# A change to a kernel

A Trainium2 kernel in raw Bass. Each change is traced through the code before it is run; then its result is given, and at the end why.

## The inputs

The reference program's inputs, by name, type and shape:

~~~text
x: float32 [1, 384, 384, 128]
L0_conv_norm_a: float32 [128]
L0_conv_norm_b: float32 [128]
L0_conv_Wl: float32 [128, 128]
L0_conv_bl: float32 [128]
L0_conv_Wr: float32 [128, 128]
L0_conv_br: float32 [128]
L0_conv_Wlg: float32 [128, 128]
L0_conv_blg: float32 [128]
L0_conv_Wrg: float32 [128, 128]
L0_conv_brg: float32 [128]
L0_conv_Wog: float32 [128, 128]
L0_conv_bog: float32 [128]
L0_conv_on_a: float32 [128]
L0_conv_on_b: float32 [128]
L0_conv_Wo: float32 [128, 128]
L0_conv_bo: float32 [128]
L0_ffn_gate_w: float32 [64, 128]
L0_ffn_gate_b: float32 [64]
L0_ffn_weight1: float32 [64, 129, 512]
L0_ffn_weight2: float32 [64, 513, 128]
~~~

## The kernel

This version passes the check below. Parts that the changes do not touch are left out, as marked.

~~~python
import math
from contextlib import ExitStack
import numpy as np
import concourse.bass as bass
from concourse import mybir
FP32 = mybir.dt.float32
BF16 = mybir.dt.bfloat16
F32R = mybir.dt.float32r
U32 = mybir.dt.uint32
I32 = mybir.dt.int32
ALU = mybir.AluOpType
ACT = mybir.ActivationFunctionType
AXX = mybir.AxisListType.X
P = 128
CHUNK = 512
TILES = CHUNK // P
CENTRED = 5
TOP = 8
PARTS = 3
P_BITS = 7
TILE_BITS = 3
STEP_BITS = P_BITS + TILE_BITS
EPS_CONV_IN = 1e-6
EPS = 1e-5
def shifted(i, b, k):
    return i + (b + k) // 2, (b + k) % 2
def in_range(i, b, k, steps):
    return not isinstance(i, int) or 0 <= 2 * i + b + k < steps
def mark(per_step, step, k):
    return per_step * (step + 2) + k
def chunk_mark(per_chunk, chunk, k):
    return per_chunk * (chunk + 4) + k
def settle(engine, tick):
    engine.sem_inc(tick, 1)
def pairs(engine, steps, body, drain=0, cuts=(), lead=2):
    first, last = lead, steps // 2 - 2
    for i in range(first):
        body(i)
    edges = [first + (last - first) * n // (len(cuts) + 1) for n in range(len(cuts) + 2)]
    for n in range(len(cuts) + 1):
        if edges[n] < edges[n + 1]:
            with engine.Fori(edges[n], edges[n + 1]) as i:
                body(i)
        if n < len(cuts):
            cuts[n]()
    for i in range(last, steps // 2 + drain):
        body(i)
def quads(engine, steps, body, drain=0):
    last = steps // 4 - 1
    body(0)
    with engine.Fori(1, last) as j:
        body(j)
    for j in range(last, steps // 4 + drain):
        body(j)
def shifted4(j, r, k):
    return j + (r + k) // 4, (r + k) % 4
def in_range4(j, r, k, steps):
    return not isinstance(j, int) or 0 <= 4 * j + r + k < steps
def halves_of(j, r):
    return 2 * j + r // 2, r % 2
def build(nc, x, norm_a, norm_b, Wl, bl, Wr, br, Wlg, blg, Wrg, brg, Wog, bog, on_a, on_b, Wo, bo,
          gate_w, gate_b, weight1, weight2, out):
    STEPS, DIM = x.shape[0], x.shape[3]
    EXPERTS, _, HIDDEN = weight1.shape
    TOKENS = STEPS * 2 * CHUNK
    GRID = math.isqrt(TOKENS)
    assert GRID * GRID == TOKENS
    NT = GRID // P
    HC = HIDDEN // P
    PICKS = TOP * EXPERTS
    GROUPS = PICKS // P
    BAND = 32
    BANDS = P // BAND
    SIDE = EXPERTS // BANDS
    WGROUP = 2 * BANDS
    WLOADS = EXPERTS // WGROUP
    KR = 2 * PARTS * PARTS
    out_rows = out.rearrange("s p t d -> (s p t) d")
    left_d = nc.dram_tensor("left_d", (DIM, TOKENS), FP32, kind="Internal").ap()
    right_d = nc.dram_tensor("right_d", (DIM, TOKENS), FP32, kind="Internal").ap()
    gate_d = nc.dram_tensor("gate_d", (DIM, TOKENS), FP32, kind="Internal").ap()
    mixed_d = nc.dram_tensor("mixed_d", (DIM, TOKENS), FP32, kind="Internal").ap()
    stat_d = nc.dram_tensor("stat_d", (2 * PARTS, TOKENS), BF16, kind="Internal").ap()
    picks_d = nc.dram_tensor("picks_d", (TOP, EXPERTS), FP32, kind="Internal").ap()
    with ExitStack() as ctx:
        def sb(name, shape, dt=FP32):
            return ctx.enter_context(nc.sbuf_tensor(name, shape, dt))
        def sem(name):
            return ctx.enter_context(nc.semaphore(name))
# ... lines 90 to 92 left out
        def carve(pattern, **dims):
            size = int(np.prod(list(dims.values())))
            view = arena[:, used[0]:used[0] + size].rearrange(f"p ({pattern}) -> p {pattern}", **dims)
            used[0] += size
            return view
# ... lines 98 to 118 left out
        w2_in_w1 = arena[:, :].rearrange("p (j g c n) -> p j g c n", j=SIDE, g=BANDS, c=HC)
        late_arena = arena[:, W1_WORDS - 8 * CHUNK:].rearrange("p (k b h n) -> p k b h n", k=2, b=2, h=2)
        gated = late_arena[:, 0]
        summed = late_arena[:, 1].rearrange("p b h (c d) -> p b h c d", c=TILES)
        with ExitStack() as stage1_ctx:
            def early(name, shape, dt=FP32):
                return stage1_ctx.enter_context(nc.sbuf_tensor(name, shape, dt))
# ... lines 126 to 128 left out
        HI, LO = range(2)
        with ExitStack() as stage2_ctx:
            lr_parts = [stage2_ctx.enter_context(nc.sbuf_tensor(f"{name}_parts", [P, 2, 2, NT, GRID], F32R))
                        for name in ("left", "right")]
        LEFT, RIGHT = range(2)
        work = sb("work", [P, 2 * WGROUP * HIDDEN])
        tail_used = [WGROUP * HIDDEN]
        def tail(size):
            tail_used[0] += size
            assert tail_used[0] <= 2 * WGROUP * HIDDEN
            return work[:, tail_used[0] - size:tail_used[0]]
        wv = work[:, :].rearrange("p (k b h n) -> p k b h n", k=4, b=2, h=2)
        ot, gt = wv[:, 0], wv[:, 1]
        xs = wv[:, 2].rearrange("p b h (c d) -> p b h c d", c=TILES)
# ... lines 143 to 147 left out
        CANDS = STEPS * TOP
        WINDOWS = SIDE * BAND
# ... lines 150 to 159 left out
        A_COL, B_COL, BLG, BL, BRG, BR, BOG, ONA = range(8)
# ... lines 161 to 169 left out
        bn = sb("bn", [P, 2, TILES, 2, 3])
        mv = sb("mv", [P, GROUPS, 2])
        MEAN, SQUARES = 1, 2
        def mean_of(b, t):
            return bn[:, b, t // 2, t % 2, MEAN:MEAN + 1]
        def over_tiles(v):
            return v.rearrange("p (q t) -> p q t", t=2)
        def two_tiles(v):
            return v.rearrange("p t d -> p d t")
        def six(v):
            return v.rearrange("p t k -> p (t k)")
        vv = sb("vv", [P, 2, 2 * TILES])
        rs = sb("rs", [P, 2, 2 * TILES])
        mhalf = sb("mhalf", [P, 2 * TILES])
        rcol = sb("rcol", [P, 2, 2 * TILES])
        mx = sb("mx", [P, 2, TOP])
        ix = sb("ix", [P, 2, TOP], U32)
        negmax = sb("negmax", [P, 2, 1])
        gsum = sb("gsum", [EXPERTS, 1])
        half_off = sb("half_off", [P, 1])
# ... lines 190 to 196 left out
        both = sb("both", [EXPERTS, 2, 2 * TOP])
# ... lines 198 to 210 left out
        earlier = tail(2 * PICKS - P)
# ... lines 212 to 222 left out
        def windows(words):
            return words.rearrange("p (g w) -> p g w", g=BANDS)
        def diagonal(w):
            return w[:, :, 0:(SIDE - 1) * (BAND + 1) + 1:BAND + 1]
# ... lines 227 to 236 left out
        banks = ctx.enter_context(nc.psum_tensor("banks", [P, 8, CHUNK], FP32))
        ps = [banks[:, n] for n in range(8)]
        HT_BANK = (3, 4, 6, 7)
# ... lines 240 to 247 left out
        s_dve = sem("s_dve")
        s_tick_dve = sem("s_tick_dve")
        s_tick_sp = sem("s_tick_sp")
        s_tick_pool = sem("s_tick_pool")
        s_xin = [sem(f"s_xin{b}") for b in range(2)]
        s_bn = sem("s_bn")
        s_var = sem("s_var")
        s_rstd = sem("s_rstd")
# ... lines 256 to 280 left out
        s_rtc = sem("s_rtc")
        s_oin = [sem(f"s_oin{b}") for b in range(2)]
        s_x3 = [sem(f"s_x3{b}") for b in range(2)]
        s_sin = [sem(f"s_sin{r}") for r in range(4)]
        s_rc = sem("s_rc")
        s_c3 = sem("s_c3")
        s_w3 = sem("s_w3")
        s_g3 = sem("s_g3")
        s_z3 = sem("s_z3")
        s_r3 = sem("s_r3")
        s_zr = sem("s_zr")
        s_ra = sem("s_ra")
        s_v3 = sem("s_v3")
        s_n3 = sem("s_n3")
        s_y3 = sem("s_y3")
        s_t3 = sem("s_t3")
        s_p3 = sem("s_p3")
        s_l3 = sem("s_l3")
        s_m3 = sem("s_m3")
        s_k3 = sem("s_k3")
        s_e3 = sem("s_e3")
        s_q3 = sem("s_q3")
        s_ost = [sem(f"s_ost{b}") for b in range(2)]
        s_w1 = sem("s_w1")
        s_w2 = [sem(f"s_w2{n}") for n in range(WLOADS)]
# ... lines 306 to 333 left out
        def by_channel(t, h=None):
            return t.rearrange("c (s n) -> c s n", n=2 * CHUNK)
# ... lines 336 to 343 left out
        N_CONST = 5 + 1 + 8 + 1
        N_CONST2 = 2 + BANDS
        N_EXACT = 3 * PARTS
        N_FIRST = 3
# ... lines 348 to 350 left out
        def _(sp):
            def load_x(i, b):
                sp.wait_ge(s_xhat, mark(1, 2 * i + b - 2, 1))
                sp.wait_ge(s_xhp, mark(1, 2 * i + b - 2, 1))
                sp.dma_start(xin[:, b], x[2 * i + b]).then_inc(s_xin[b], 16)
            load_x(0, 0)
            load_x(0, 1)
            for n, w in enumerate((Wlg, Wl, Wrg, Wr, Wog)):
                sp.dma_start(wcat[:, n, :], w).then_inc(s_const, 16)
            sp.dma_start(wo_sb[:, :], Wo).then_inc(s_const, 16)
            for n, v in enumerate((norm_a, norm_b, blg, bl, brg, br, bog, on_a)):
                sp.dma_start(cols[:, n:n + 1], v.rearrange("(p o) -> p o", o=1)).then_inc(s_const, 16)
            sp.dma_start(gate_nat[:, :], gate_w).then_inc(s_const, 16)
            load_x(1, 0)
            load_x(1, 1)
            def stage1(i):
                for b in range(2):
                    s = 2 * i + b
                    if in_range(i, b, 4, STEPS):
                        load_x(*shifted(i, b, 4))
                    sp.wait_ge(s_prod, mark(4, s, 3))
                    sp.dma_start(left_w[:, s, :], left_sb[:, b]).then_inc(s_lst[b], 16)
                    sp.wait_ge(s_prod, mark(4, s, 4))
                    sp.dma_start(right_w[:, s, :], right_sb[:, b]).then_inc(s_rst[b], 16)
                    sp.wait_ge(s_sig, mark(6, s, 6))
                    sp.dma_start(gate_w_d[:, s, :], gate_sb[:, b]).then_inc(s_gst[b], 16)
# ... lines 377 to 380 left out
            def load_channel(i, b):
                sp.wait_ge(s_lo2, mark(2, 2 * i + b - 2, 2))
                sp.dma_start(rch[:, b], right_r[2 * i + b]).then_inc(s_right[b], 16)
                sp.dma_start(lch[:, b], left_r[2 * i + b]).then_inc(s_left[b], 16)
            def stage2(i):
                for b in range(2):
                    if in_range(i, b, 2, DIM):
                        load_channel(*shifted(i, b, 2))
                    if in_range(i, b, -1, DIM):
                        store_mixed(*shifted(i, b, -1))
            def store_mixed(i, b):
                sp.wait_ge(s_ev, mark(2, 2 * i + b, 1))
                sp.dma_start(mixed_w[2 * i + b], mix[:, b]).then_inc(s_mst[b], 16)
# ... lines 394 to 399 left out
            def load_mixed(i, b):
                s = 2 * i + b
                sp.wait_ge(s_g3, mark(2, s - 2, 2))
                sp.dma_start(ot[:, b], mixed_r[s]).then_inc(s_oin[b], 16)
                sp.dma_start(gt[:, b], gate_r[s]).then_inc(s_oin[b], 16)
            def load_parts(j, r):
                s = 4 * j + r
                if not isinstance(j, int) or j > 0:
                    sp.wait_ge(s_z3, mark(2, s - 4, 2))
                settle(sp, s_tick_sp)
                sp.dma_start(statrow[0:KR, r], stat_r[s].broadcast_to([PARTS, 2 * PARTS, 2 * CHUNK])).then_inc(s_sin[r], 16)
            def load_x3(i, b):
                sp.dma_start(wv[:, 2, b].rearrange("p h (c d) -> p (h c) d", c=TILES), x[2 * i + b]).then_inc(s_x3[b], 16)
            def store_result(i, b):
                s = 2 * i + b
                sp.wait_ge(s_r3, mark(1, s, 1))
                sp.wait_ge(s_ra, mark(1, s, 1))
                settle(sp, s_tick_sp)
                sp.dma_start(out[s], late_arena[:, 1, b].rearrange("p h (c d) -> p (h c) d", c=TILES)).then_inc(s_ost[b], 16)
            def stage3(j):
                for r in range(4):
                    if in_range4(j, r, 3, STEPS):
                        load_parts(*shifted4(j, r, 3))
                    if in_range4(j, r, 2, STEPS):
                        load_mixed(*halves_of(*shifted4(j, r, 2)))
                    if in_range4(j, r, -1, STEPS):
                        store_result(*halves_of(*shifted4(j, r, -1)))
                    if in_range4(j, r, 1, STEPS):
                        load_x3(*halves_of(*shifted4(j, r, 1)))
            load_mixed(0, 0)
# ... lines 430 to 434 left out
            for g in range(BANDS):
                sp.dma_start(b2_row[BAND * g:BAND * g + SIDE, :], weight2[SIDE * g:SIDE * (g + 1), HIDDEN, :]).then_inc(s_const2, 16)
            for half in range(2):
                sp.wait_ge(s_split, half + 1)
                for q in range(PARTS * half, PARTS * (half + 1)):
                    sp.dma_start(stat_w[q], split[:, q]).then_inc(s_stst, 16)
            sp.wait_ge(s_stst, 16 * 2 * PARTS)
# ... lines 442 to 445 left out
            def load_w2(n):
                for j in range(2):
                    dst = w2_in_work[:, j] if n < 1 else w2_in_w1[:, 2 * n - 2 + j]
                    sp.dma_start(dst.rearrange("p g c n -> p g (c n)"), w2_view[2 * n + j]).then_inc(s_w2[n], 16)
# ... lines 450 to 474 left out
        def _(pool):
            made = [0]
            def alone(instruction):
                made[0] += 1
                instruction.then_inc(s_pool0, 1)
                pool.wait_ge(s_pool0, made[0])
# ... lines 481 to 484 left out
            def rstd(i, b):
                pool.wait_ge(s_var, mark(1, 2 * i + b, 1))
                nc.gpsimd.tensor_tensor(rs[:, b], vv[:, b], mhalf[:, 0:2 * TILES], ALU.pow).then_inc(s_rstd, 1)
            def centre_rest(i, b):
                pool.wait_ge(s_rstd, mark(1, 2 * i + b, 1))
                pool.wait_ge(s_xt, mark(2, 2 * i + b - 2, 2))
                settle(pool, s_tick_pool)
                for t in range(CENTRED, 2 * TILES):
                    last = nc.gpsimd.tensor_scalar(xhat[:, b, t], xin[:, b, t], mean_of(b, t),
                                                   rs[:, b, t:t + 1], ALU.subtract, ALU.mult)
                last.then_inc(s_xhp, 1)
            def low_half(i, b, c):
                pool.wait_ge(s_xn, chunk_mark(1, 2 * (2 * i + b) + c, 1))
                nc.gpsimd.tensor_tensor(x_parts[:, LO, b, c], xn[:, b, c], x_parts[:, HI, b, c], ALU.subtract).then_inc(s_lo, 1)
            def stage1(i):
                for b in range(2):
                    if in_range(i, b, 2, STEPS):
                        centre_rest(*shifted(i, b, 2))
                    if in_range(i, b, 1, STEPS):
                        low_half(*shifted(i, b, 1), 0)
                    if in_range(i, b, 3, STEPS):
                        rstd(*shifted(i, b, 3))
                    if in_range(i, b, 1, STEPS):
                        low_half(*shifted(i, b, 1), 1)
            rstd(0, 0)
            centre_rest(0, 0)
# ... lines 511 to 541 left out
            def columns(i, b):
                s = 2 * i + b
                pool.wait_ge(s_r3, mark(1, s - 2, 1))
                pool.wait_ge(s_zr, mark(1, s - 2, 1))
                nc.gpsimd.tensor_copy(rcol[:, b], rstd_tok[:, bass.ds(s * 2 * TILES, 2 * TILES)]).then_inc(s_rc, 1)
            def gate(i, b):
                for h in range(2):
                    pool.wait_ge(s_w3, mark(2, 2 * i + b, h + 1))
                    nc.gpsimd.tensor_tensor(gated[:, b, h], gated[:, b, h], gt[:, b, h], ALU.mult).then_inc(s_g3, 1)
            def residual_rest(i, b):
                pool.wait_ge(s_x3[b], 16 * (i + 1))
                pool.wait_ge(s_zr, mark(1, 2 * i + b, 1))
                half = late_arena[:, 1, b, 1]
                nc.gpsimd.tensor_tensor(half, half, wv[:, 2, b, 1], ALU.add).then_inc(s_ra, 1)
            def negate_max(i, b):
                pool.wait_ge(s_e3, mark(1, 2 * i + b - 2, 1))
                pool.wait_ge(s_m3, mark(2, 2 * i + b, 1))
                settle(pool, s_tick_pool)
                nc.gpsimd.tensor_scalar(negmax[:, b], mx[:, b, 0:1], -1.0, 0.0, ALU.mult, ALU.add).then_inc(s_k3, 1)
            def keep(i):
                pool.wait_ge(s_m3, mark(2, 2 * i + 1, 2))
                nc.gpsimd.tensor_copy(cand[:, bass.ds(2 * i, 2), :], mx[:, :, :])
                nc.gpsimd.tensor_copy(cidx[:, bass.ds(2 * i, 2), :], ix[:, :, :]).then_inc(s_q3, 1)
            def scales(i, b):
                s = 2 * i + b
                pool.wait_ge(s_v3, mark(1, s, 1))
                pool.wait_ge(s_y3, mark(2, s - 2, 2))
                nc.gpsimd.tensor_tensor(rs[:, b], vv[:, b], mhalf[:, 0:2 * TILES], ALU.pow).then_inc(s_n3, 1)
            def stage3(i):
                for b in range(2):
                    if in_range(i, b, 1, STEPS):
                        columns(*shifted(i, b, 1))
                        gate(*shifted(i, b, 1))
                    if in_range(i, b, -4, STEPS):
                        negate_max(*shifted(i, b, -4))
                        if b:
                            keep(i - 2)
                    if in_range(i, b, -1, STEPS):
                        scales(*shifted(i, b, -1))
                    if in_range(i, b, 0, STEPS):
                        residual_rest(i, b)
            pool.wait_ge(s_rtc, NT * NT)
            columns(0, 0)
            gate(0, 0)
            pairs(pool, STEPS, stage3, drain=2)
            for b in range(2):
                pool.wait_ge(s_ost[b], 16 * (STEPS // 2))
            pool.wait_ge(s_t3, mark(2, STEPS - 1, 2))
            nc.gpsimd.memset(b1_row, 0.0).then_inc(s_clear, 1)
# ... lines 591 to 599 left out
            pool.wait_ge(s_gvar, 1)
            nc.gpsimd.tensor_tensor(rs[:, 0, 0:GROUPS], vv[:, 0, 0:GROUPS], mhalf[:, 0:GROUPS], ALU.pow).then_inc(s_gr, 1)
            pool.wait_ge(s_h1, 1)
            nc.gpsimd.memset(win2_words[0], 0.0).then_inc(s_clear, 1)
# ... lines 604 to 609 left out
        def _(act):
# ... lines 611 to 614 left out
            act.sem_inc(s_y3, 2 * 2)
            act.sem_inc(s_zr, 2)
            act.sem_inc(s_p3, 2 * 2)
            act.sem_inc(s_e3, 2)
            act.wait_ge(s_const, 16 * N_CONST)
            def scaled(i, b, c):
                n = 2 * (2 * i + b) + c
                act.wait_ge(s_xt, chunk_mark(1, n, 1))
                act.wait_ge(s_lo, chunk_mark(1, n - 4, 1))
                act.wait_ge(s_proj, chunk_mark(5, n - 4, 5))
                for dst in (xn[:, b, c], x_parts[:, HI, b, c]):
                    last = nc.scalar.activation(dst, ps[c][:, :], ACT.Identity, bias=cols[:, B_COL:B_COL + 1],
                                                scale=cols[:, A_COL:A_COL + 1])
                last.then_inc(s_xn, 1)
            def stage1(i):
                for b in range(2):
                    for c in range(2):
                        s, n = 2 * i + b, 2 * (2 * i + b) + c
                        if in_range(i, b, 1, STEPS):
                            scaled(*shifted(i, b, 1), c)
                        act.wait_ge(s_proj, chunk_mark(5, n, 1))
                        act.wait_ge(s_prod, chunk_mark(2, n - 2, 1))
# ... lines 637 to 647 left out
            def high_halves(i, b):
                act.wait_ge(s_right[b], 16 * (i + 1))
                act.wait_ge(s_mix, mark(1, 2 * i + b - 2, 1))
                nc.scalar.copy(lr_parts[RIGHT][:, HI, b], rch[:, b]).then_inc(s_hi2, 1)
                act.wait_ge(s_left[b], 16 * (i + 1))
                nc.scalar.copy(lr_parts[LEFT][:, HI, b], lch[:, b]).then_inc(s_hi2, 1)
            def stage2(i):
                for b in range(2):
                    if in_range(i, b, 1, DIM):
                        high_halves(*shifted(i, b, 1))
                    if in_range(i, b, -1, DIM):
                        evacuate(*shifted(i, b, -1))
            def evacuate(i, b):
                d = 2 * i + b
                act.wait_ge(s_mst[b], 16 * i)
                act.wait_ge(s_acc, mark(1, d - 2, 1))
                act.wait_ge(s_mix, mark(1, d, 1))
                mixed = banks[:, NT * b:NT * (b + 1), 0:GRID]
                nc.scalar.activation(mix[:, b], mixed, ACT.Copy, scale=1.0 / GRID).then_inc(s_ev, 1)
                nc.scalar.activation(mixsq[:, b], mixed, ACT.Square, scale=1.0 / GRID).then_inc(s_ev, 1)
            high_halves(0, 0)
            pairs(act, DIM, stage2, drain=1)
# ... lines 670 to 680 left out
            act.wait_ge(s_stst, 16 * 2 * PARTS)
            act.wait_ge(s_rtp, NT * NT)
            for b in range(2):
                act.wait_ge(s_mst[b], 16 * (DIM // 2))
                act.wait_ge(s_gst[b], 16 * (STEPS // 2))
                act.wait_ge(s_lst[b], 16 * (STEPS // 2))
                act.wait_ge(s_rst[b], 16 * (STEPS // 2))
            w1_view = weight1[:, 0:DIM, :].rearrange("(g j) p n -> j p g n", g=BANDS)
            def load_w1(n):
                j, first = n // 2, BANDS // 2 * (n % 2)
                some = slice(first, first + BANDS // 2)
                act.dma_start(w1_sb[:, j, some], w1_view[j, :, some]).then_inc(s_w1, 16)
            def exponentials(i, b):
                s = 2 * i + b
                act.wait_ge(s_m3, mark(2, s, 2))
                act.wait_ge(s_k3, mark(1, s, 1))
                act.wait_ge(s_e3, mark(1, s - 1, 1))
                nc.scalar.activation(expo[:, :], ps[6 + b][:, :], ACT.Exp, bias=negmax[:, b],
                                     accum_out=csum[:, bass.ds(s, 1)]).then_inc(s_e3, 1)
            def scale_rest(i, b):
                s = 2 * i + b
                act.wait_ge(s_rc, mark(1, s, 1))
                act.wait_ge(s_ost[b], 16 * i)
                act.wait_ge(s_y3, mark(2, s - 2, 2))
                act.wait_ge(s_z3, mark(2, s, 2))
                for c in range(TILES):
                    last = nc.scalar.activation(summed[:, b, 1, c], ps[3][:, c * P:(c + 1) * P], ACT.Copy,
                                                scale=rcol[:, b, TILES + c:TILES + c + 1])
                last.then_inc(s_zr, 1)
            def copy_transposed(i, b):
                s = 2 * i + b
                act.wait_ge(s_l3, mark(2, s - 2, 2))
                for h in range(2):
                    act.wait_ge(s_t3, mark(2, s, h + 1))
                    nc.scalar.copy(yt[:, b, h], ps[4 + h][:, :]).then_inc(s_p3, 1)
            def normalise(i, b):
                s = 2 * i + b
                act.wait_ge(s_n3, mark(1, s, 1))
                act.wait_ge(s_t3, mark(2, s - 2, 2))
                for h in range(2):
                    for c in range(TILES):
                        k = TILES * h + c
                        last = nc.scalar.activation(ys[:, b, h, c], summed[:, b, h, c], ACT.Copy, scale=rs[:, b, k:k + 1])
                    last.then_inc(s_y3, 1)
            def stage3(i):
                for b in range(2):
                    if in_range(i, b, 0, STEPS):
                        scale_rest(i, b)
                    if in_range(i, b, -4, STEPS):
                        exponentials(*shifted(i, b, -4))
                    if in_range(i, b, -1, STEPS):
                        normalise(*shifted(i, b, -1))
                    if in_range(i, b, -2, STEPS):
                        copy_transposed(*shifted(i, b, -2))
            cuts = [lambda n=n: load_w1(n) for n in range(4 * (WLOADS - 1))]
            pairs(act, STEPS, stage3, drain=2, cuts=cuts)
            act.wait_ge(s_z3, mark(2, STEPS - 1, 2))
            for b in range(2):
                act.wait_ge(s_ost[b], 16 * (STEPS // 2))
# ... lines 740 to 744 left out
            nc.scalar.activation(zscale[:, :], both[:, 0, 0:2 * TOP:TOP], ACT.Exp, bias=negbest[:, :]).then_inc(s_we, 1)
            nc.scalar.activation(pick[:, 1, :], best[:, :], ACT.Exp, bias=negbest[:, :]).then_inc(s_we, 1)
            act.wait_ge(s_pre, 1)
            nc.scalar.activation(hid, hid, ACT.Gelu).then_inc(s_hid, 1)
        @block.vector
        def _(dve):
            chain = [0]
            def link(instruction):
                chain[0] += 1
                instruction.then_inc(s_dve, 1)
                dve.wait_ge(s_dve, chain[0])
            for s_, n in ((s_bn, 1), (s_var, 1), (s_xhat, 1), (s_prod, 4), (s_acc, 1),
                          (s_w3, 2), (s_r3, 1), (s_v3, 1), (s_m3, 2)):
                dve.sem_inc(s_, 2 * n)
            for s_, n in ((s_lo2, 2), (s_rstd, 1), (s_xhp, 1), (s_lo, 2), (s_rc, 1), (s_g3, 2), (s_ra, 1), (s_n3, 1), (s_k3, 1), (s_q3, 1)):
                dve.sem_inc(s_, 2 * n)
            def statistics(i, b):
                s = 2 * i + b
                dve.wait_ge(s_xin[b], 16 * (i + 1))
                dve.wait_ge(s_xhp, mark(1, s - 2, 1))
                settle(dve, s_tick_dve)
                for q in range(TILES):
                    last = nc.vector.bn_stats(six(bn[:, b, q]), two_tiles(xin[:, b, 2 * q:2 * q + 2]))
                last.then_inc(s_bn, 1)
                dve.wait_ge(s_bn, mark(1, s, 1))
                nc.vector.tensor_scalar(over_tiles(vv[:, b]), bn[:, b, :, :, SQUARES], (1.0 + EPS) / DIM, EPS_CONV_IN * EPS,
                                        ALU.mult, ALU.add).then_inc(s_var, 1)
            def centre(i, b):
                dve.wait_ge(s_rstd, mark(1, 2 * i + b, 1))
                dve.wait_ge(s_xt, mark(2, 2 * i + b - 2, 2))
                for t in range(CENTRED):
                    last = nc.vector.tensor_scalar(xhat[:, b, t], xin[:, b, t], mean_of(b, t),
                                                   rs[:, b, t:t + 1], ALU.subtract, ALU.mult)
                last.then_inc(s_xhat, 1)
            def product(i, b, c, side):
                n = 2 * (2 * i + b) + c
                stored, bank, col, sig, dst = ((s_lst, 3, BL, sig_l, left_sb), (s_rst, 5, BR, sig_r, right_sb))[side]
                dve.wait_ge(stored[b], 16 * i)
                dve.wait_ge(s_sig, chunk_mark(3, n, side + 1))
                dve.wait_ge(s_proj, chunk_mark(5, n, 2 * side + 2))
                nc.vector.scalar_tensor_tensor(out=dst[:, b, CHUNK * c:CHUNK * (c + 1)], in0=ps[bank][:, :],
                                               scalar=cols[:, col:col + 1], in1=sig[:, c], op0=ALU.add,
                                               op1=ALU.mult).then_inc(s_prod, 1)
            def stage1(i):
                for b in range(2):
                    if in_range(i, b, 2, STEPS):
                        centre(*shifted(i, b, 2))
                    product(i, b, 0, 0)
                    product(i, b, 0, 1)
                    if in_range(i, b, 3, STEPS):
                        statistics(*shifted(i, b, 3))
                    product(i, b, 1, 0)
                    product(i, b, 1, 1)
            statistics(0, 0)
            dve.wait_ge(s_const, 16 * N_CONST)
            link(nc.vector.tensor_reduce(gsum[:, :], gate_nat[:, :], AXX, ALU.add))
            link(nc.vector.tensor_scalar(gsum[:, :], gsum[:, :], 1.0 / DIM, None, ALU.mult))
            nc.vector.tensor_scalar(gate_nat[:, :], gate_nat[:, :], gsum[:, :], None, ALU.subtract).then_inc(s_gmean, 1)
# ... lines 803 to 813 left out
            def low_halves(i, b):
                for n, (side, whole) in enumerate(((RIGHT, rch), (LEFT, lch))):
                    dve.wait_ge(s_hi2, mark(2, 2 * i + b, n + 1))
                    parts = lr_parts[side]
                    nc.vector.tensor_tensor(parts[:, LO, b], whole[:, b], parts[:, HI, b], ALU.subtract).then_inc(s_lo2, 1)
            def split_rows():
                dve.wait_ge(s_exact, 16 * N_EXACT)
                dve.wait_ge(s_pool0, N_POOL0)
                for q in range(2):
                    link(nc.vector.tensor_scalar(exact[:, q, :], exact[:, q, :], rowsign[:, q:q + 1], None, ALU.mult))
                link(nc.vector.tensor_copy(exact_p[:, 0], exact[:, :, :]))
                link(nc.vector.tensor_tensor(exact_lo[:, :, :], exact[:, :, :], exact_p[:, 0], ALU.subtract))
                link(nc.vector.tensor_copy(exact_p[:, 1], exact_lo[:, :, :]))
                link(nc.vector.tensor_tensor(exact_lo[:, :, :], exact_lo[:, :, :], exact_p[:, 1], ALU.subtract))
                nc.vector.tensor_copy(exact_p[:, 2], exact_lo[:, :, :]).then_inc(s_setup, 1)
            def moments(i, b):
                d = 2 * i + b
                dve.wait_ge(s_ev, mark(2, d, 1))
                dve.wait_ge(s_acc, mark(1, d - 1, 1))
                nc.vector.tensor_tensor(sum1[:, :, :], sum1[:, :, :], mix[:, b], ALU.add)
                dve.wait_ge(s_ev, mark(2, d, 2))
                nc.vector.tensor_tensor(sum2[:, :, :], sum2[:, :, :], mixsq[:, b], ALU.add).then_inc(s_acc, 1)
            def stage2(i):
                for b in range(2):
                    if in_range(i, b, 1, DIM):
                        low_halves(*shifted(i, b, 1))
                    if isinstance(i, int) and 2 * i + b == DIM:
                        split_rows()
                    if in_range(i, b, -1, DIM):
                        moments(*shifted(i, b, -1))
            low_halves(0, 0)
            pairs(dve, DIM, stage2, drain=1)
# ... lines 846 to 850 left out
            for t in range(NT):
                nc.vector.tensor_scalar(sum2[:, t], sum2[:, t], 0.0, EPS, ALU.max, ALU.add).then_inc(s_mom, 1)
            def split3(value, first):
                link(nc.vector.tensor_copy(split[:, first], value))
                link(nc.vector.tensor_tensor(value, value, split[:, first], ALU.subtract))
                link(nc.vector.tensor_copy(split[:, first + 1], value))
                link(nc.vector.tensor_tensor(value, value, split[:, first + 1], ALU.subtract))
                link(nc.vector.tensor_copy(split[:, first + 2], value))
# ... lines 859 to 863 left out
            link(nc.vector.tensor_tensor(newton, newton, sum2, ALU.mult))
            link(nc.vector.tensor_scalar(newton, newton, -0.5, 1.5, ALU.mult, ALU.add))
            nc.vector.tensor_tensor(rstd_map, rstd_map, newton, ALU.mult).then_inc(s_rmap, 1)
            dve.wait_ge(s_rmap, 1)
# ... lines 868 to 870 left out
            def weighted(i, b):
                for h in range(2):
                    dve.wait_ge(s_oin[b], 32 * (i + 1))
                    dve.wait_ge(s_c3, mark(2, 2 * i + b, h + 1))
                    dve.wait_ge(s_z3, mark(2, 2 * i + b - 2, h + 1))
                    nc.vector.scalar_tensor_tensor(out=gated[:, b, h], in0=ot[:, b, h], scalar=cols[:, ONA:ONA + 1],
                                                   in1=ps[h][:, :], op0=ALU.mult, op1=ALU.add).then_inc(s_w3, 1)
            def residual(i, b):
                s = 2 * i + b
                dve.wait_ge(s_rc, mark(1, s, 1))
                dve.wait_ge(s_x3[b], 16 * (i + 1))
                dve.wait_ge(s_ost[b], 16 * i)
                dve.wait_ge(s_y3, mark(2, s - 2, 2))
                dve.wait_ge(s_z3, mark(2, s, 1))
                for c in range(TILES):
                    last = nc.vector.scalar_tensor_tensor(out=summed[:, b, 0, c], in0=ps[2][:, c * P:(c + 1) * P],
                                                          scalar=rcol[:, b, c:c + 1], in1=xs[:, b, 0, c],
                                                          op0=ALU.mult, op1=ALU.add)
                last.then_inc(s_r3, 1)
            def statistics3(i, b, h):
                summed_by = (s_r3, s_ra)[h]
                dve.wait_ge(summed_by, mark(1, 2 * i + b, 1))
                for q in range(TILES // 2):
                    last = nc.vector.bn_stats(six(bn[:, b, TILES // 2 * h + q]), two_tiles(summed[:, b, h, 2 * q:2 * q + 2]))
                if h:
                    last.then_inc(s_bn, 1)
            def moments3(i, b):
                s = 2 * i + b
                dve.wait_ge(s_bn, mark(1, STEPS + s, 1))
                dve.wait_ge(s_n3, mark(1, s - 2, 1))
                settle(dve, s_tick_dve)
                nc.vector.tensor_scalar(over_tiles(vv[:, b]), bn[:, b, :, :, SQUARES], 1.0 / DIM, EPS,
                                        ALU.mult, ALU.add).then_inc(s_v3, 1)
            def best_values(i, b):
                s = 2 * i + b
                dve.wait_ge(s_l3, mark(2, s, 2))
                dve.wait_ge(s_q3, 2 + i)
                dve.wait_ge(s_k3, mark(1, s - 2, 1))
                settle(dve, s_tick_dve)
                nc.vector.max(mx[:, b], ps[6 + b][:, :]).then_inc(s_m3, 1)
            def best_places(i, b):
                s = 2 * i + b
                dve.wait_ge(s_m3, mark(2, s, 1))
                settle(dve, s_tick_dve)
                nc.vector.max_index(ix[:, b], mx[:, b], ps[6 + b][:, :]).then_inc(s_m3, 1)
            def stage3(i):
                for b in range(2):
                    if in_range(i, b, 1, STEPS):
                        weighted(*shifted(i, b, 1))
                    if in_range(i, b, -1, STEPS):
                        statistics3(*shifted(i, b, -1), 0)
                        statistics3(*shifted(i, b, -1), 1)
                        moments3(*shifted(i, b, -1))
                    if in_range(i, b, 0, STEPS):
                        residual(i, b)
                    if in_range(i, b, -3, STEPS):
                        best_values(*shifted(i, b, -3))
                        best_places(*shifted(i, b, -3))
            weighted(0, 0)
            pairs(dve, STEPS, stage3, drain=2)
            dve.wait_ge(s_const2, 16 * N_CONST2)
            dve.wait_ge(s_q3, 2 + STEPS // 2)
            dve.wait_ge(s_e3, mark(1, STEPS - 1, 1))
            flat = "p s k -> p (s k)"
            link(nc.vector.scalar_tensor_tensor(out=cidx[:, :, :], in0=cidx[:, :, :], scalar=half_off[:, :],
                                                in1=base[:, :, :], op0=ALU.add, op1=ALU.add))
            link(nc.vector.tensor_scalar(cand[:, :, :], cand[:, :, :], gb_col[:, :], None, ALU.add))
            link(nc.vector.max(pack[:, 0:TOP], cand[:, :, :].rearrange(flat)))
            nc.vector.tensor_scalar(negm[:, :], pack[:, 0:1], -1.0, None, ALU.mult).then_inc(s_nm, 1)
            link(nc.vector.max_index(posu[:, :], pack[:, 0:TOP], cand[:, :, :].rearrange(flat)))
            link(nc.vector.tensor_copy(posf[:, :], posu[:, :]))
# ... lines 942 to 955 left out
            def each(v):
                return v.rearrange("p (o k) -> p o k", o=1)
            def of(v):
                return v.rearrange("p (k o) -> p k o", o=1)
            square, eight = [EXPERTS, 2 * TOP, 2 * TOP], [EXPERTS, TOP, 2 * TOP]
            for q, (dst, op) in enumerate(((ahead, ALU.is_gt), (same, ALU.is_equal), (sooner, ALU.is_lt))):
                v = both[:, q // 2]
                last = nc.vector.tensor_tensor(dst, each(v).broadcast_to(square), of(v).broadcast_to(square), op)
            link(last)
            link(nc.vector.tensor_tensor(same, same, sooner, ALU.mult))
            link(nc.vector.tensor_tensor(ahead, ahead, same, ALU.add))
            link(nc.vector.tensor_reduce(rank[:, :], ahead, AXX, ALU.add))
            link(nc.vector.tensor_tensor(chosen, each(rank[:, :]).broadcast_to(eight),
                                         of(place[0:EXPERTS, 0:TOP]).broadcast_to(eight), ALU.is_equal))
            nc.vector.tensor_tensor(same[:, 0:TOP], chosen, each(both[:, 0]).broadcast_to(eight), ALU.mult)
            link(nc.vector.tensor_tensor(sooner[:, 0:TOP], chosen, each(both[:, 1]).broadcast_to(eight), ALU.mult))
            nc.vector.tensor_reduce(best[:, :], same[:, 0:TOP], AXX, ALU.add)
            link(nc.vector.tensor_reduce(pick[:, 0, :], sooner[:, 0:TOP], AXX, ALU.add))
            nc.vector.tensor_scalar(negbest[:, :], best[:, 0:1], -1.0, None, ALU.mult).then_inc(s_nm, 1)
            dve.wait_ge(s_we, 3)
# ... lines 976 to 989 left out
            for g in range(GROUPS):
                last = nc.vector.bn_stats(six(bn[:, 0, g]), xg[:, g])
            link(last)
            for g in range(GROUPS):
                last = nc.vector.bn_aggr(mv[:, g], six(bn[:, 0, g]))
            link(last)
            nc.vector.tensor_scalar(vv[:, 0, 0:GROUPS], mv[:, :, 1], 1.0, EPS, ALU.mult, ALU.add).then_inc(s_gvar, 1)
            dve.wait_ge(s_gr, 1)
            link(nc.vector.tensor_tensor(rw[:, :], rs[:, 0, 0:GROUPS], rowpick[:, 1, :], ALU.mult))
# ... lines 999 to 1011 left out
            link(nc.vector.scalar_tensor_tensor(out=scatf[:, :], in0=seen[:, :], scalar=float(TOKENS),
                                                in1=rowf[:, :], op0=ALU.mult, op1=ALU.add))
            nc.vector.tensor_copy(scatidx[:, :], scatf[:, :])
            dve.wait_ge(s_prow, 16 * BANDS)
            for k in range(TOP):
# ... lines 1017 to 1019 left out
                if k:
                    link(nc.vector.tensor_tensor(wt[:, :], wt[:, :], wtk[:, :], ALU.add))
            dve.wait_ge(s_b1, 16 * BANDS)
            dve.wait_ge(s_h1, WLOADS)
            nc.vector.tensor_tensor(hid, b1_row, ps[2][:, :], ALU.add).then_inc(s_pre, 1)
            dve.wait_ge(s_clear, 4)
            for c in range(HC):
# ... lines 1027 to 1029 left out
            dve.wait_ge(s_h2, 1)
            nc.vector.tensor_tensor(eo[:, :], b2_row[:, :], ps[1][:, 0:DIM], ALU.add).then_inc(s_eo, 1)
            dve.wait_ge(s_del, 1)
            for g in range(GROUPS):
                nc.vector.tensor_tensor(yg[:, g], xg[:, g], ps[5][:, g * DIM:(g + 1) * DIM], ALU.add).then_inc(s_new, 1)
        @block.tensor
        def _(pe):
            for s_, n in ((s_xt, 2), (s_proj, 10), (s_mix, 1), (s_c3, 2), (s_z3, 2), (s_t3, 2), (s_l3, 2)):
                pe.sem_inc(s_, 2 * n)
            TERMS = ((LO, HI), (HI, LO), (HI, HI))
            def transposes(i, b, c):
                s, n = 2 * i + b, 2 * (2 * i + b) + c
                pe.wait_ge(s_xhat, mark(1, s, 1))
                if c:
                    pe.wait_ge(s_xhp, mark(1, s, 1))
                pe.wait_ge(s_xn, chunk_mark(1, n - 2, 1))
                for t in range(TILES):
                    last = nc.tensor.transpose(ps[c][:, t * P:(t + 1) * P], xhat[:, b, TILES * c + t], ident[:, :])
                last.then_inc(s_xt, 1)
            def projections(i, b, c):
                n = 2 * (2 * i + b) + c
                pe.wait_ge(s_lo, chunk_mark(1, n, 1))
                free = ((s_sig, 3, 1), (s_prod, 2, 1), (s_sig, 3, 2), (s_prod, 2, 2), (s_sig, 3, 3))
                for k, (reader, per, at) in enumerate(free):
                    pe.wait_ge(reader, chunk_mark(per, n - 1, at))
                    for wq, xq in TERMS:
                        last = nc.tensor.matmul(ps[2 + k][:, :], w_parts[:, wq, k], x_parts[:, xq, b, c],
                                                start=((wq, xq) == TERMS[0]), stop=((wq, xq) == TERMS[-1]))
                    last.then_inc(s_proj, 1)
            def stage1(i):
                for b in range(2):
                    for c in range(2):
                        if in_range(i, b, 1, STEPS):
                            transposes(*shifted(i, b, 1), c)
                        projections(i, b, c)
            pe.wait_ge(s_pool0, N_FIRST)
# ... lines 1066 to 1075 left out
            def stage2(i):
                for b in range(2):
# ... lines 1078 to 1080 left out
                    for rq, lq in terms:
                        ready = {(HI, HI): (s_hi2, 2), (LO, HI): (s_lo2, 1), (HI, LO): (s_lo2, 2)}[rq, lq]
                        pe.wait_ge(ready[0], mark(2, d, ready[1]))
                        for t in range(NT):
                            for k in range(NT):
                                last = nc.tensor.matmul(
                                    ps[NT * b + t][:, 0:GRID], lr_parts[RIGHT][:, rq, b, k, t * P:(t + 1) * P],
                                    lr_parts[LEFT][:, lq, b, k], start=((rq, lq) == terms[0] and k == 0),
                                    stop=((rq, lq) == terms[-1] and k == NT - 1))
                    last.then_inc(s_mix, 1)
            pairs(pe, DIM, stage2)
# ... lines 1092 to 1097 left out
                        pe.wait_ge(s_rtc, n - 1)
                    nc.tensor.transpose(ps[n % 2][:, 0:P], rstd_map[:, t, c * P:(c + 1) * P], ident[:, :]).then_inc(s_rtp, 1)
            def outer(j, r):
                s = 4 * j + r
                pe.wait_ge(s_sin[r], 16 * (j + 1))
                for h in range(2):
                    pe.wait_ge(s_w3, mark(2, s - 1, h + 1))
                    nc.tensor.matmul(ps[h][:, :], coef[:, 0, :], statrow[:, r, h, :], start=True, stop=True).then_inc(s_c3, 1)
            def project(j, r):
                s, b = 4 * j + r, r % 2
                for h in range(2):
                    pe.wait_ge(s_g3, mark(2, s, h + 1))
                    pe.wait_ge((s_r3, s_zr)[h], mark(1, s - 1, 1))
                    for c in range(TILES):
                        tok = slice(c * P, (c + 1) * P)
                        nc.tensor.matmul(ps[2 + h][:, tok], gated[:, b, h, tok], wo_sb[:, :], start=True, stop=False)
                        last = nc.tensor.matmul(ps[2 + h][:, tok], statrow[:, r, h, tok], coef[:, 1, :], start=False, stop=True)
                    last.then_inc(s_z3, 1)
            def transposes3(i, b):
                s = 2 * i + b
                for h in range(2):
                    pe.wait_ge(s_y3, mark(2, s, h + 1))
                    pe.wait_ge(s_p3, mark(2, s - 1, h + 1))
                    for c in range(TILES):
                        last = nc.tensor.transpose(ps[4 + h][:, c * P:(c + 1) * P], ys[:, b, h, c], ident[:, :])
                    last.then_inc(s_t3, 1)
            def logits(i, b):
                s = 2 * i + b
                pe.wait_ge(s_e3, mark(1, s - 2, 1))
                for h in range(2):
                    pe.wait_ge(s_p3, mark(2, s, h + 1))
                    nc.tensor.matmul(ps[6 + b][EXPERTS * h:EXPERTS * (h + 1), :], gate_t[:, :], yt[:, b, h],
                                     start=True, stop=True).then_inc(s_l3, 1)
            def stage3(j):
                for r in range(4):
                    if in_range4(j, r, 1, STEPS):
                        outer(*shifted4(j, r, 1))
                    if in_range4(j, r, 0, STEPS):
                        project(j, r)
                    if in_range4(j, r, -3, STEPS):
                        logits(*halves_of(*shifted4(j, r, -3)))
                    if in_range4(j, r, -2, STEPS):
                        transposes3(*halves_of(*shifted4(j, r, -2)))
# ... lines 1141 to 1144 left out
            quads(pe, STEPS, stage3, drain=1)
            pe.wait_ge(s_r3, mark(1, STEPS - 1, 1))
            pe.wait_ge(s_zr, mark(1, STEPS - 1, 1))
            pe.wait_ge(s_p3, mark(2, STEPS - 1, 2))
            pe.wait_ge(s_e3, mark(1, STEPS - 1, 1))
            pe.wait_ge(s_yg, 1)
            for g in range(GROUPS):
# ... lines 1152 to 1166 left out
            for n in range(WLOADS):
                pe.wait_ge(s_w2[n], 32)
                for j in (2 * n, 2 * n + 1):
                    w2 = w2_in_work[:, j] if n == 0 else w2_in_w1[:, j - 2]
                    for c in range(HC):
                        for g in range(BANDS):
                            last = nc.tensor.matmul(ps[1][BAND * g:BAND * (g + 1), 0:DIM], win2[c][:, g, BAND * j:BAND * (j + 1)],
                                                    w2[:, g, c], start=(j == 0 and c == 0), stop=(j == SIDE - 1 and c == HC - 1))
            last.then_inc(s_h2, 1)
            pe.wait_ge(s_eo, 1)
# ... lines 1177 to 1179 left out
_INS = ["x", "L0_conv_norm_a", "L0_conv_norm_b", "L0_conv_Wl", "L0_conv_bl", "L0_conv_Wr", "L0_conv_br",
# ... lines 1181 to 1183 left out
def by_step(a):
    return a.reshape(-1, 2 * TILES, P, a.shape[-1]).transpose(0, 2, 1, 3)
def by_token(a, shape):
    return np.ascontiguousarray(a.transpose(0, 2, 1, 3)).reshape(shape)
def kernel(**inputs):
# ... lines 1189 to 1192 left out
    for name in _INS:
# ... lines 1194 to 1196 left out
        args.append(nc.dram_tensor(f"in_{name}_dram", a.shape, mybir.dt.from_np(a.dtype), kind="ExternalInput").ap())
    result = nc.dram_tensor("out_0_dram", arrays["in_x_dram"].shape, FP32, kind="ExternalOutput").ap()
# ... lines 1199 to 1202 left out
~~~

## The check

Each version is built for the chip and then run in the instruction-level simulator with its race detector on. The run must end, and the outputs must be finite and agree with the reference within bounds. A version can fail by a data race, a semaphore race, a deadlock, NaN or inf, wrong values, a read of memory that it has not written, or a refusal by the build. The simulator fills memory that was never written with NaN and refuses most reads of bytes that still belong to an earlier tile.

## Change 1, to the kernel above

~~~diff
--- before.py
+++ after.py
@@ -15,6 +15,7 @@
 CHUNK = 512
 TILES = CHUNK // P
 CENTRED = 5
+WHOLE = 1
 TOP = 8
 PARTS = 3
 P_BITS = 7
@@ -551,31 +552,34 @@
             def residual_rest(i, b):
                 pool.wait_ge(s_x3[b], 16 * (i + 1))
                 pool.wait_ge(s_zr, mark(1, 2 * i + b, 1))
-                half = late_arena[:, 1, b, 1]
-                nc.gpsimd.tensor_tensor(half, half, wv[:, 2, b, 1], ALU.add).then_inc(s_ra, 1)
-            def negate_max(i, b):
-                pool.wait_ge(s_e3, mark(1, 2 * i + b - 2, 1))
-                pool.wait_ge(s_m3, mark(2, 2 * i + b, 1))
-                settle(pool, s_tick_pool)
-                nc.gpsimd.tensor_scalar(negmax[:, b], mx[:, b, 0:1], -1.0, 0.0, ALU.mult, ALU.add).then_inc(s_k3, 1)
+                rest = late_arena[:, 1, b, 1, WHOLE * P:]
+                nc.gpsimd.tensor_tensor(rest, rest, wv[:, 2, b, 1, WHOLE * P:], ALU.add).then_inc(s_ra, 1)
             def keep(i):
                 pool.wait_ge(s_m3, mark(2, 2 * i + 1, 2))
                 nc.gpsimd.tensor_copy(cand[:, bass.ds(2 * i, 2), :], mx[:, :, :])
                 nc.gpsimd.tensor_copy(cidx[:, bass.ds(2 * i, 2), :], ix[:, :, :]).then_inc(s_q3, 1)
+            def variances(i, b):
+                s = 2 * i + b
+                pool.wait_ge(s_bn, mark(1, STEPS + s, 1))
+                pool.wait_ge(s_n3, mark(1, s - 1, 1))
+                settle(pool, s_tick_pool)
+                nc.gpsimd.tensor_scalar(over_tiles(vv[:, b]), bn[:, b, :, :, SQUARES], 1.0 / DIM, EPS,
+                                        ALU.mult, ALU.add).then_inc(s_v3, 1)
             def scales(i, b):
                 s = 2 * i + b
                 pool.wait_ge(s_v3, mark(1, s, 1))
                 pool.wait_ge(s_y3, mark(2, s - 2, 2))
+                settle(pool, s_tick_pool)
                 nc.gpsimd.tensor_tensor(rs[:, b], vv[:, b], mhalf[:, 0:2 * TILES], ALU.pow).then_inc(s_n3, 1)
             def stage3(i):
                 for b in range(2):
                     if in_range(i, b, 1, STEPS):
                         columns(*shifted(i, b, 1))
                         gate(*shifted(i, b, 1))
-                    if in_range(i, b, -4, STEPS):
-                        negate_max(*shifted(i, b, -4))
-                        if b:
-                            keep(i - 2)
+                    if in_range(i, b, -1, STEPS):
+                        variances(*shifted(i, b, -1))
+                    if b and in_range(i, b, -4, STEPS):
+                        keep(i - 2)
                     if in_range(i, b, -1, STEPS):
                         scales(*shifted(i, b, -1))
                     if in_range(i, b, 0, STEPS):
@@ -690,6 +694,11 @@
                 j, first = n // 2, BANDS // 2 * (n % 2)
                 some = slice(first, first + BANDS // 2)
                 act.dma_start(w1_sb[:, j, some], w1_view[j, :, some]).then_inc(s_w1, 16)
+            def negate_max(i, b):
+                s = 2 * i + b
+                act.wait_ge(s_m3, mark(2, s, 1))
+                act.wait_ge(s_e3, mark(1, s - 1, 1))
+                nc.scalar.activation(negmax[:, b], mx[:, b, 0:1], ACT.Copy, scale=-1.0).then_inc(s_k3, 1)
             def exponentials(i, b):
                 s = 2 * i + b
                 act.wait_ge(s_m3, mark(2, s, 2))
@@ -703,7 +712,7 @@
                 act.wait_ge(s_ost[b], 16 * i)
                 act.wait_ge(s_y3, mark(2, s - 2, 2))
                 act.wait_ge(s_z3, mark(2, s, 2))
-                for c in range(TILES):
+                for c in range(WHOLE, TILES):
                     last = nc.scalar.activation(summed[:, b, 1, c], ps[3][:, c * P:(c + 1) * P], ACT.Copy,
                                                 scale=rcol[:, b, TILES + c:TILES + c + 1])
                 last.then_inc(s_zr, 1)
@@ -724,6 +733,8 @@
                     last.then_inc(s_y3, 1)
             def stage3(i):
                 for b in range(2):
+                    if in_range(i, b, -4, STEPS):
+                        negate_max(*shifted(i, b, -4))
                     if in_range(i, b, 0, STEPS):
                         scale_rest(i, b)
                     if in_range(i, b, -4, STEPS):
@@ -881,26 +892,24 @@
                 dve.wait_ge(s_x3[b], 16 * (i + 1))
                 dve.wait_ge(s_ost[b], 16 * i)
                 dve.wait_ge(s_y3, mark(2, s - 2, 2))
-                dve.wait_ge(s_z3, mark(2, s, 1))
-                for c in range(TILES):
-                    last = nc.vector.scalar_tensor_tensor(out=summed[:, b, 0, c], in0=ps[2][:, c * P:(c + 1) * P],
-                                                          scalar=rcol[:, b, c:c + 1], in1=xs[:, b, 0, c],
-                                                          op0=ALU.mult, op1=ALU.add)
+                for h, tiles in enumerate((TILES, WHOLE)):
+                    dve.wait_ge(s_z3, mark(2, s, h + 1))
+                    for c in range(tiles):
+                        k = TILES * h + c
+                        last = nc.vector.scalar_tensor_tensor(out=summed[:, b, h, c], in0=ps[2 + h][:, c * P:(c + 1) * P],
+                                                              scalar=rcol[:, b, k:k + 1], in1=xs[:, b, h, c],
+                                                              op0=ALU.mult, op1=ALU.add)
                 last.then_inc(s_r3, 1)
             def statistics3(i, b, h):
                 summed_by = (s_r3, s_ra)[h]
                 dve.wait_ge(summed_by, mark(1, 2 * i + b, 1))
+                if not h:
+                    dve.wait_ge(s_v3, mark(1, 2 * i + b - 2, 1))
+                settle(dve, s_tick_dve)
                 for q in range(TILES // 2):
                     last = nc.vector.bn_stats(six(bn[:, b, TILES // 2 * h + q]), two_tiles(summed[:, b, h, 2 * q:2 * q + 2]))
                 if h:
                     last.then_inc(s_bn, 1)
-            def moments3(i, b):
-                s = 2 * i + b
-                dve.wait_ge(s_bn, mark(1, STEPS + s, 1))
-                dve.wait_ge(s_n3, mark(1, s - 2, 1))
-                settle(dve, s_tick_dve)
-                nc.vector.tensor_scalar(over_tiles(vv[:, b]), bn[:, b, :, :, SQUARES], 1.0 / DIM, EPS,
-                                        ALU.mult, ALU.add).then_inc(s_v3, 1)
             def best_values(i, b):
                 s = 2 * i + b
                 dve.wait_ge(s_l3, mark(2, s, 2))
@@ -920,7 +929,6 @@
                     if in_range(i, b, -1, STEPS):
                         statistics3(*shifted(i, b, -1), 0)
                         statistics3(*shifted(i, b, -1), 1)
-                        moments3(*shifted(i, b, -1))
                     if in_range(i, b, 0, STEPS):
                         residual(i, b)
                     if in_range(i, b, -3, STEPS):
@@ -1107,7 +1115,9 @@
                 s, b = 4 * j + r, r % 2
                 for h in range(2):
                     pe.wait_ge(s_g3, mark(2, s, h + 1))
-                    pe.wait_ge((s_r3, s_zr)[h], mark(1, s - 1, 1))
+                    pe.wait_ge(s_r3, mark(1, s - 1, 1))
+                    if h:
+                        pe.wait_ge(s_zr, mark(1, s - 1, 1))
                     for c in range(TILES):
                         tok = slice(c * P, (c + 1) * P)
                         nc.tensor.matmul(ps[2 + h][:, tok], gated[:, b, h, tok], wo_sb[:, :], start=True, stop=False)
~~~

### Trace

1. Hunks in order.
- `WHOLE = 1`: new constant.
- Pool `residual_rest`: the add covers columns 128 onward of `late_arena[:, 1, b, 1]` and `wv[:, 2, b, 1]`. Pool `negate_max` is removed with its waits on `s_e3`, `s_m3`. New `variances`: reads `bn`, writes `vv`, increments `s_v3`. `scales` gains a `settle`. Pool order becomes columns, gate, variances, keep, scales, residual_rest.
- ACT gains `negate_max`: reads `mx`, writes `negmax`, increments `s_k3`.
- ACT `scale_rest`: c runs 1..3, reading `ps[3][:, 128:512]`.
- ACT `stage3`: `negate_max(s-4)` comes first.
- DVE `residual`: also h=1, c=0, reading `ps[3][:, 0:128]`, writing `summed[:, b, 1, 0]`. `statistics3` gains an `s_v3` wait and a `settle`. `moments3` is removed with its waits on `s_bn`, `s_n3`.
- DVE `stage3`: the `moments3` call is removed.
- PE `project`: waits `s_r3` for both h, and `s_zr` for h=1.

2. Is every tile of `summed[:, b, 1]` still formed once? P=128, CHUNK=512, TILES=4. Tile 0: DVE, k = 4·1+0 = 4, `ps[3][:, 0:128] * rcol[:, b, 4] + xs[:, b, 1, 0]`. Tiles 1..3: ACT scales by `rcol[:, b, 5..7]`, Pool adds `wv[:, 2, b, 1, 128:]`. `xs` is `wv[:, 2]` split into tiles, so tile 0 is columns 0:128. Coverage is exact and the residual is added once per column. The new DVE instruction has one PSUM tensor input; Pool touches SBUF only.

3. Who reads bank 3 now? `ps[3]` is `banks[:, 3]`, one bank of 512 fp32, all 128 partitions. Before the change DVE read only `ps[2]` in `residual` and ACT alone read `ps[3]`. Now both read bank 3 for the same step s.
- PE: `last.then_inc(s_z3, 1)` per h; `s_z3` is preloaded to 4. After step 0: 5 (h=0), 6 (h=1).
- DVE h=1: `dve.wait_ge(s_z3, mark(2, s, 2))` = 2(s+2)+2 = 6 at s=0, then reads `ps[3][:, 0:128]`.
- ACT: `act.wait_ge(s_z3, mark(2, s, 2))` = 6 at s=0, then reads `ps[3][:, 128:256]`, `[256:384]`, `[384:512]`.
One increment releases both engines.

4. Does another wait place one reader after the other? ACT's waits in `scale_rest(s)`: `s_rc` (Pool `columns(s)`), `s_ost[b]` at 16·i (store of s-2), `s_y3` for s-2 (its own), `s_z3`. Trace each back to DVE's `s_r3`:
- `columns(s)` waits `s_r3` at `mark(1, s-2, 1)`: step s-2 only.
- PE `project(s)` waits `s_r3` at `mark(1, s-1, 1)`: step s-1 only.
- The new `negate_max(s-4)` ahead of it waits `s_m3` at `mark(2, s-4, 1)`. `best_values(s-4)` sits in DVE iteration s-1, after `residual(s-1)` and before `residual(s)`.
So ACT is ordered after `residual(s-1)`, never after `residual(s)`.
DVE's waits in `residual(s)`: `s_rc`, `s_x3`, `s_ost`, `s_y3` for s-2, `s_z3`. Before it in the same iteration, `statistics3(s-1, 1)` waits `s_ra` for s-1, which follows `s_zr` for s-1. `weighted(s+1)` waits `s_c3` from `outer(s+1)`, issued on PE before `project(s)`. `best_values(s-4)` waits `s_l3` for s-4, `s_k3` for s-6 and `s_q3`, all from earlier iterations. Nothing reaches `scale_rest(s)`.
Numbers: s=0, DVE needs `s_rc`≥3, `s_x3[0]`≥16, `s_ost[0]`≥0, `s_y3`≥2, `s_z3`≥6; ACT needs `s_rc`≥3, `s_ost[0]`≥0, `s_y3`≥2, `s_z3`≥6. s=5 (i=2, b=1): both at `s_z3`≥16. Last step: both at 2(STEPS+1)+2. The pair is unordered on every step.

5. Do disjoint columns and read against read make it harmless? The Trainium skill, "PSUM — Partial Sum Buffer", states that any two engines on one bank and quadrant at once raise a collision error, that a ScalarE read with a VectorE read is included, that disjoint columns do not help, and that colliding readers mostly get wrong data. Both readers span all four quadrants of bank 3. This is a PSUM bank conflict, first possible at s=0 of stage 3.

6. PE's overwrite of banks 2 and 3. `project(s)` h=0 waits `s_r3` ≥ `mark(1, s-1, 1)` = s+2; preload 2 meets s=0, and the last `residual(0)` instruction gives 3 for s=1. That increment now rides on the h=1 instruction, which follows the four bank 2 reads on DVE. h=1 adds `s_zr` ≥ s+2. Both readers of bank 3 are covered against the write. A cycle? `residual(s-1)` needs `s_z3` h=1 of s-1, issued before `project(s)`; none.

7. `variances` on Pool. `bn[:, b]` for step s: waits `s_bn` ≥ STEPS+s+3; preload 2 plus STEPS from stage 1 plus s+1 matches. Rewrite of `bn[:, b]` at s+2: `statistics3` h=0 waits `s_v3` ≥ `mark(1, s, 1)` = s+3, the increment of `variances(s)`. At s=0 and 1 the waits are 1 and 2, under the preload of 2. `vv[:, b]` rewrite: `s_n3` ≥ `mark(1, s-1, 1)` means `scales(s-1)` is complete, a count that includes `scales(s-2)`, the last reader. `scales(s)` waits `s_v3` ≥ s+3 for the write. After the loop DVE rewrites `bn[:, 0]` and `vv[:, 0]`; it first waits `s_e3` for the last step, which follows logits, transposes, normalise, scales and variances of that step. Closed by `s_e3`.

8. Cycles through Pool. Pool iteration s: `variances(s-1)` needs `statistics3(s-1)` in DVE iteration s, which needs `residual_rest(s-1)` from Pool iteration s-1 and `variances(s-3)`. `keep(i-2)` at s=2i+1 needs `best_places(s-4)` from DVE iteration s-1, whose `s_q3` wait of 2+(i-2) is met by `keep(i-3)` in Pool iteration s-2. Every edge points backward. With `drain=2` the last iteration 2i+b = STEPS+3 still issues `keep(STEPS//2-1)`.

9. ACT `negate_max(s)`. `mx[:, b]` is written before `s_m3` ≥ `mark(2, s, 1)` = 5 at s=0. `negmax[:, b]` was last read by `exponentials(s-2)`; `s_e3` ≥ s+2 covers s-1. `exponentials(s)` waits `s_k3` ≥ s+3. `best_values(s+2)` waits `s_k3` for s: that is DVE iteration s+5 on ACT iteration s+4, backward. Copy with an immediate scale is an ordinary ACTIVATE on SBUF. No fault here.

10. Loads and stores. `store_result(s)` waits `s_r3` and `s_ra` for s, covering the writers of half 1 and both readers of `xs`. `load_x3(s+2)` is issued after it on SP. `statistics3(s, 1)` reads tile 0 after the h=0 wait on `s_r3`. `columns(s+2)` waits `s_r3` and `s_zr` for s before rewriting `rcol`. The storage of `ys` and some prologue lines are left out; the finding does not rest on them.

11. Weighing. Values, semaphore counts and progress close in steps 2 and 6 to 10. The one open fault is steps 3 to 5: DVE and ACT read bank 3 on the same `s_z3` count with no edge either way, on every step from s=0. The run is expected to stop on a PSUM bank conflict; a pass would need the detector to let two readers of disjoint columns through.

Verdict before the run: it fails with a data race (chance of passing: 12 in 100).

### Result

The version failed with a data race.

~~~text
PsumBankConflict: PSUM bank conflict (core 0): Activation READ(banks) and the earlier DVE READ(banks) both use PSUM bank 3, partitions 0-31, and nothing orders them: the earlier instruction is DVE instruction #2576 and engine Activation is only synchronized with DVE instructions through #2569.
Prior Instruction I-7332 : DVE TensorScalarPtr wait:S[s_z3]>=6 out=[dt.float32@arena_set+31232:[[32768, 128], [1, 128]]] in=[dt.float32@banks_set+1536:[[4096, 128], [1, 128]], dt.float32@rcol_set+4:[[16, 128], [1, 1]], dt.float32@work_set+4608:[[8192, 128], [1, 128]]] op0=AluOpType.mult reverse0=False op1=AluOpType.add reverse1=False apply_transpose=False is_tensor_scalar_addr=False is_scalar_tensor_tensor=True is_tensor_tensor_scan=False negate_second_output=False  update:S[s_r3]++1
Current Instruction I-1823 : ACT Activation wait:S[s_z3]>=6 out=[dt.float32@arena_set+31360:[[32768, 128], [1, 128]]] in=[dt.float32@banks_set+1664:[[4096, 128], [1, 128]], 0, dt.float32@rcol_set+5:[[16, 128], [1, 1]], 0] func=ActivationFunctionType.Copy 
~~~

## Trying a fix

Steps 3 to 5 found this: DVE #2576 reads bank 3 (`banks_set+1536`), ACT reads from +1664, both on `s_z3>=6`, and ACT is synchronized only through #2569. The repair supplies a DVE-to-ACT edge: `scale_rest(s)` waits for `s_r3` of step s, incremented after DVE's last read.

~~~diff
--- before.py
+++ after.py
@@ -713,4 +713,5 @@
                 act.wait_ge(s_y3, mark(2, s - 2, 2))
                 act.wait_ge(s_z3, mark(2, s, 2))
+                act.wait_ge(s_r3, mark(1, s, 1))
                 for c in range(WHOLE, TILES):
                     last = nc.scalar.activation(summed[:, b, 1, c], ps[3][:, c * P:(c + 1) * P], ACT.Copy,
~~~

At s=0 ACT now waits for `s_r3` ≥ 3, past DVE's bank 3 read. `residual(s+1)` already follows `scale_rest(s)` through `s_zr` and `s_z3`, so its uncounted increment is ordered. `residual(s)` needs `s_y3` of s-2 and `s_ra` of s-1, both behind earlier ACT iterations, so no cycle appears. A hidden fault in the moved `variances` or `negate_max` is the remaining risk; their counts close, so passing is likely. Chance of passing: 88 in 100.

The patched version passed the check.

The pass confirms that the `s_r3` edge closes the reported conflict and that the remaining code meets the check; the patched version was not run on a chip. The patch cures the fault and keeps the whole change. It gives up any overlap of `scale_rest(s)` with `residual(s)`, including that function's four bank 2 reads, which need no order against ACT. The printed lines also leave another place, which was not run: a wait in `residual(s)` for `s_zr` of step s, before its h=1 instruction only, would order the two bank 3 reads the other way and leave the bank 2 reads free; no wait printed in `scale_rest(s)` leads back to `residual(s)`.

## Why change 1 failed

The deciding rule comes from the message and from the Trainium skill, "PSUM — Partial Sum Buffer", which agree: two engines must not use one bank and quadrant at once, reads and disjoint columns included. Before the change the split went by bank: `residual` read only `ps[2]`, and ACT alone read `ps[3]`. By that page a chip is harmed when the reads overlap: a collision error and mostly wrong data (not run on a chip).

The trace in hindsight. Steps 3 to 5 decided it, and they hold. The first run settles step 11's doubt: the detector does not let two readers of disjoint columns through. Step 7's `s_bn` count rests in part on left-out stage 1 lines; step 10 names the storage of `ys` as left out and does not rest on it. The patched version leaves `variances`, the ACT `negate_max` and PE's waits as the change made them, so its pass supports steps 6 to 10, in the simulator only and with one more edge from DVE to ACT. No second fault showed.

To carry over. When a change splits the evacuation of a matmul result between VectorE and ScalarE, map each reader's slice to its PSUM bank and quadrant; two engines released by the same semaphore count onto one bank and quadrant, with nothing else to order them, conflict even on disjoint columns and even when both only read.
